# Two attention stages, dense MLPs and a capacity-limited mixture of experts

A Trainium2 kernel in raw Bass, and a series of changes to it. Each change is traced through the code, then its result is given.

Each engine runs its own queue, and semaphore counts alone order them. A first phase walks the 32 batches of 256 rows through two attention stages, an MLP and a shared expert; it also routes rows into 64 experts of 128 slots and stores them in xrows and out. A second phase, driven by each_expert, gathers the rows of each expert into one of XD = 4 buffers xg. The tensor engine turns these rows and multiplies them in PSUM, the scalar and vector engines apply the gate and the routing weight, and gpsimd adds the result into out by an indirect DMA. Rows that expert e shares with expert e + 1 are found by match against ps_row; their add goes to a spare row of out, and carried brings their value into the next expert's sum.

## The inputs

The reference program's inputs, by name, type and shape:

~~~text
x: float32 [32, 256, 256]
ctx_1024: float32 [32, 77, 256]
mask_1xSxS2_ff0: float32 [1, 256, 77]
g_xattn: float32 [2]
g_ffn: float32 [2]
L0_xattn_kernel_q: float32 [1, 1, 256, 256]
L0_xattn_kernel_k: float32 [1, 1, 256, 256]
L0_xattn_kernel_v: float32 [1, 1, 256, 256]
L0_xattn_bias_q: float32 [256]
L0_xattn_bias_k: float32 [256]
L0_xattn_bias_v: float32 [256]
L0_ffn_k0: bool [512, 1024]
L0_ffn_k1: bool [1024, 1024]
L0_ffn_k2: bool [1024, 256]
L0_ffn_s0: float32 []
L0_ffn_s1: float32 []
L0_ffn_s2: float32 []
L1_xattn_Wq: float32 [256, 256]
L1_xattn_Wkv: float32 [32, 256]
L1_xattn_Wc: float32 [256, 256]
L1_ffn_gate_w: float32 [256, 64]
L1_ffn_shared_gate_w: float32 [256, 1]
L1_ffn_shared_gate_up_w: float32 [256, 1024]
L1_ffn_shared_down_w: float32 [512, 256]
L1_ffn_expert_gate_up_w: float32 [64, 256, 256]
L1_ffn_expert_down_w: float32 [64, 128, 256]
~~~

## The kernel

This version passes the check below. Parts that the changes do not touch are left out, as marked.

~~~python
from contextlib import ExitStack
import numpy as np
import concourse.bass as bass
from concourse import mybir
F32 = mybir.dt.float32
F16 = mybir.dt.float16
BF16 = mybir.dt.bfloat16
I32 = mybir.dt.int32
U32 = mybir.dt.uint32
U8 = mybir.dt.uint8
ALU = mybir.AluOpType
ACT = mybir.ActivationFunctionType
AX = mybir.AxisListType.X
P = 128
NB, S, D = 32, 256, 256
S2 = 77
T2, C2 = S // P, D // P
F = 1024
FK = F // P
H, DH = 16, 16
HC = P // DH
HB = HC // 2
VW = DH + 1
E, IE, IS, CAP, TOPK = 64, 128, 512, 128, 8
SK = IS // P
NT = NB * S
XR = D + E
EPS = 1e-5
WS = 64.0
HS = 1.0 / 32
NEG = -1e30
XD = 4
GUESS = float(0x5F3759DF - (2 ** 23 + 2 ** 31) // 2)
def w(eng, sem, value):
    if isinstance(value, int) and value <= 0:
        return
    eng.wait_ge(sem, value)
class Many:
    def __init__(self, sem, per):
        self.sem, self.per = sem, per
    def nth(self, j, b):
        return b * self.per + j + 1
class Steps:
    def __init__(self, eng, sem, per):
        self.eng, self.sem, self.per = eng, sem, per
    def start(self, b):
        self.base, self.k = b * self.per, 0
    def did(self, ins):
        ins.then_inc(self.sem, 1)
        self.k += 1
        assert self.k <= self.per
    def wait(self):
        self.eng.wait_ge(self.sem, self.base + self.k)
    def end(self):
        assert self.k == self.per, (self.k, self.per)
def build(nc, x, ctxT, maskT, g_xattn, g_ffn, wq0, wk0, wv0, bq0, bk0, bv0, k0, k1, k2, s0, s1, s2,
          wqT1, wkvT1, wcT1, gates_w, sgu_w, sdown_w, egu_w, edown_w, out, xrows, table):
    es = ExitStack()
    with es:
        def sb(name, shape, dt=F32):
            return es.enter_context(nc.sbuf_tensor(name, shape, dt))
        def sem(name):
            return es.enter_context(nc.semaphore(name))
        def sems(name, n):
            return [sem(f"{name}{i}") for i in range(n)]
        def many(name, per):
            return Many(sem(name), per)
        bank = [es.enter_context(nc.psum_tensor(f"bank{i}", [P, 512], F32)) for i in range(2)]
        ps_lg = es.enter_context(nc.psum_tensor("ps_lg", [P, 2, 512], F32))
        ps_pt0 = es.enter_context(nc.psum_tensor("ps_pt0", [P, 512], F32))
        ps_m = es.enter_context(nc.psum_tensor("ps_m", [P, 512], F32))
        ps_tr = es.enter_context(nc.psum_tensor("ps_tr", [P, 512], F32))
        ps_yo = es.enter_context(nc.psum_tensor("ps_yo", [P, 512], F32))
        ps_pt = [ps_pt0, ps_yo]
        ps_turned = [ps_tr, ps_tr, ps_pt0, ps_tr, ps_tr]
        ps_eg = [ps_tr, ps_m]
        ps_row, ps_carried = ps_pt0, ps_yo
        def two(ap):
            return ap[:, :].rearrange("p (a n) -> p a n", a=2)
        ident = sb("ident", [P, P])
        ones16 = sb("ones16", [P, P], F16)
        before16 = sb("before16", [P, P], F16)
        row0 = sb("row0", [P, P], BF16)
        iota_k = sb("iota_k", [P, S2])
        ebase = sb("ebase", [P, E])
        headmask = sb("headmask", [P, HC])
        pad_in = sb("pad_in", [P, 1])
        threehalf = sb("threehalf", [P, T2])
        tokf = sb("tokf", [P, T2])
        toki = sb("toki", [P, T2], I32)
        sent = sb("sent", [E, CAP], I32)
        spare = sb("spare", [P, 2])
        sc = sb("sc", [P, 16])
# ... lines 94 to 104 left out
        VN = D + DH
# ... lines 106 to 213 left out
        setup_dve = sem("setup_dve")
        table_dma = sem("table_dma")
        x_in, ctx_in = sem("x_in"), sem("ctx_in")
        ln_st, ln_pool = sem("ln_st"), sem("ln_pool")
# ... lines 218 to 226 left out
        l2_rdy, x2_ok = sem("l2_rdy"), sem("x2_ok")
        pad_ok, lt_ok, sg_ok = sem("pad_ok"), sem("lt_ok"), sem("sg_ok")
        cx_ok, kr_hi = sem("cx_ok"), sem("kr_hi")
        handoff, kb_ok, ctx_hi = sem("handoff"), sem("kb_ok"), sem("ctx_hi")
# ... lines 231 to 237 left out
        wc_rdy, x3_ok = sem("wc_rdy"), sem("x3_ok")
        rt_rdy, rt_max, rt_exp, rt_dve, ch_ok = (sem(n) for n in ("rt_rdy", "rt_max", "rt_exp", "rt_dve", "ch_ok"))
        cp_rdy, pos_ev, slots_ok, scattered, xr_out = (sem(n) for n in ("cp_rdy", "pos_ev", "slots_ok", "scattered", "xr_out"))
        gu_rdy, gu_th, gu_ac, gu_dve = many("gu_rdy", 4), many("gu_th", 4), many("gu_ac", 4), sem("gu_dve")
        ac_hi, ac_lo = many("ac_hi", 4), many("ac_lo", 4)
        dn_rdy, x4_ok, x4_out, tok_ok = sem("dn_rdy"), sem("x4_ok"), sem("x4_out"), sem("tok_ok")
        e_x, e_w, e_out = sems("e_x", XD), sems("e_w", XD), sems("e_out", 2)
        ids_in, ids_f, ids_t, ids_ok, e_gid, e_aid = (
            sem(n) for n in ("ids_in", "ids_f", "ids_t", "ids_ok", "e_gid", "e_aid"))
        e_tr, e_eg, e_gu, e_th, e_ga, e_ac, e_dn, e_wt, e_y0 = (
            sem(n) for n in ("e_tr", "e_eg", "e_gu", "e_th", "e_ga", "e_ac", "e_dn", "e_wt", "e_y0"))
        e_row, e_same, e_moved, e_cr, e_y = (sem(n) for n in ("e_row", "e_same", "e_moved", "e_cr", "e_y"))
        def outs(e, u):
            return 8 * (e - u % 2) + 16
        def each_expert(eng, step, start=0):
            for e in range(start, 2 * XD):
                step(e, e % XD)
            with eng.Fori(2, E // XD - 1) as i:
                for u in range(XD):
                    step(i * XD + u, u)
            for e in range(E - XD, E):
                step(e, e % XD)
        def within(e, ahead):
            return not isinstance(e, int) or 0 <= e + ahead < E
        def fold(ap):
            return ap.rearrange("(c p) n -> p c n", p=P)
        place = [0]
        def staged(src, region=None):
            c, n = src.shape[1], src.shape[2]
            if region is None:
                region = stage[:, place[0]:place[0] + c * n]
                place[0] += c * n
            return region.rearrange("p (c n) -> p c n", c=c)
# ... lines 271 to 282 left out
        FOR_A, FOR_C, FOR_D = range(0, 5), range(5, 8), range(8, 10)
        bools = [(k0, 4), (k1, FK), (k2, FK)]
        def byte_rows(k):
            return stage_b[k][:, :].bitcast(U8).rearrange("p (c n) -> p c n", c=bools[k][1])
        block = es.enter_context(nc.Block())
        @block.sync
        def _(sp):
            def load_split(k):
                src, dst = splits[k][:2]
                sp.dma_start(dst, src).then_inc(split_in[k], 16)
            def load_bools(k):
                src, c = bools[k]
                sp.dma_start(stage_b[k][:, :].rearrange("p (c n) -> p c n", c=c),
                             src.rearrange("(c p) n -> p c n", p=P)).then_inc(bools_in[k], 16)
            def load_x(b):
                w(sp, x1_ok, b)
                sp.dma_start(x0[:, :, :], x[bass.ds(b, 1)].rearrange("o (t p) d -> p (o t) d", p=P)).then_inc(x_in, 16)
            def load_ctx(b):
                w(sp, ctx_split, b)
                sp.dma_start(ctx[:, :, :], ctxT[bass.ds(b, 1)].rearrange("o (c p) k -> p (o c) k", p=P)).then_inc(ctx_in, 16)
            def store_rows(b):
                sp.wait_ge(ch_ok, b + 1)
                sp.wait_ge(ln_nm[3], b + 1)
                sp.dma_start(xrows[bass.ds(b * S, S)].rearrange("(t p) n -> p t n", p=P), xr[:, :, :]).then_inc(xr_out, 16)
            def store_x4(b):
                sp.wait_ge(x4_ok, b + 1)
                sp.dma_start(out[bass.ds(b * S, S)].rearrange("(t p) n -> p t n", p=P), x4[:, :, :]).then_inc(x4_out, 16)
            load_x(0)
            load_ctx(0)
# ... lines 312 to 315 left out
            for dst, src in small:
                sp.dma_start(dst, src.partition_broadcast(P)).then_inc(small_dma, 16)
            sp.dma_start(bqk[:, 0, :], bq0).then_inc(small_dma, 16)
            sp.dma_start(bqk[:, 1, :], bk0).then_inc(small_dma, 16)
            sp.dma_start(mT[:, :], maskT).then_inc(small_dma, 16)
            for k in range(3):
                load_bools(k)
            for k in FOR_C:
                load_split(k)
            sp.wait_ge(consts, 1)
            sp.dma_start(table.rearrange("(e c) o -> e (c o)", c=CAP), sent[:, :]).then_inc(table_dma, 16)
            sp.wait_ge(consts2, 26)
            for k in range(3):
                sp.dma_start(out[NT + k * CAP:NT + (k + 1) * CAP], xg[0][:, 0:D]).then_inc(table_dma, 16)
            sp.wait_ge(bools_ok, 1)
            load_split(9)
            sp.wait_ge(bools_ok, 2)
            load_split(8)
            load_x(1)
# ... lines 335 to 341 left out
            load_x(4)
            with sp.Fori(3, NB - 2) as n:
                load_ctx(n + 1)
                store_x4(n - 2)
                store_rows(n - 2)
                load_x(n + 2)
            load_ctx(NB - 1)
            for b in range(NB - 4, NB):
                store_x4(b)
                store_rows(b)
            def load_weights(e, u):
                w(sp, e_dn, e - XD + 1)
                sp.dma_start(ew[u][:, 0:2, :], egu_w[bass.ds(e, 1)].rearrange("o (c p) n -> p (o c) n", p=P)).then_inc(e_w[u], 16)
                sp.dma_start(ew[u][:, 2, :], edown_w[bass.ds(e, 1)].rearrange("o p n -> p (o n)")).then_inc(e_w[u], 16)
            def load_slots():
                sp.wait_ge(scattered, 16 * T2 * TOPK * NB)
                sp.dma_start(slots_row[:, :], table.rearrange("(e c) o -> e (c o)", c=CAP)).then_inc(ids_in, 16)
            for e in range(XD):
                load_weights(e, e)
            load_slots()
            each_expert(sp, load_weights, XD)
            for par in range(2):
                sp.wait_ge(e_out[par], outs(E - 2 + par, par))
        @block.gpsimd
        def _(pool):
            g = nc.gpsimd
            g.iota(sent[:, :], pattern=[[1, CAP]], base=NT, channel_multiplier=0).then_inc(consts, 1)
            g.memset(ident[:, :], 0.0).then_inc(consts2, 1)
            g.memset(before16[:, :], 1.0).then_inc(consts2, 1)
            g.memset(row0[:, :], 1.0).then_inc(consts2, 1)
            g.memset(headmask[:, :], 1.0).then_inc(consts2, 1)
            pool.wait_ge(consts2, 4)
            g.affine_select(out=ident[:, :], in_=ident[:, :], compare_op=ALU.not_equal, fill=1.0,
                            base=0, pattern=[[-1, P]], channel_multiplier=1).then_inc(consts2, 1)
            g.affine_select(out=before16[:, :], in_=before16[:, :], compare_op=ALU.is_gt, fill=0.0,
                            base=0, pattern=[[1, P]], channel_multiplier=-1).then_inc(consts2, 1)
            g.affine_select(out=row0[:, :], in_=row0[:, :], compare_op=ALU.is_equal, fill=0.0,
                            base=0, pattern=[[0, P]], channel_multiplier=1).then_inc(consts2, 1)
            g.affine_select(out=headmask[:, :], in_=headmask[:, :], compare_op=ALU.is_ge, fill=0.0,
                            base=0, pattern=[[-DH, HC]], channel_multiplier=1).then_inc(consts2, 1)
            pool.wait_ge(consts2, 8)
            g.affine_select(out=headmask[:, :], in_=headmask[:, :], compare_op=ALU.is_gt, fill=0.0,
                            base=DH, pattern=[[DH, HC]], channel_multiplier=-1).then_inc(consts2, 1)
            g.iota(iota_k[:, :], pattern=[[1, S2]], base=0, channel_multiplier=0,
                   allow_small_or_imprecise_dtypes=True).then_inc(consts2, 1)
            g.iota(ebase[:, :], pattern=[[-CAP, E]], base=NT, channel_multiplier=0,
                   allow_small_or_imprecise_dtypes=True).then_inc(consts2, 1)
            g.iota(tokf[:, :], pattern=[[P, T2]], base=-S, channel_multiplier=1,
                   allow_small_or_imprecise_dtypes=True).then_inc(consts2, 1)
            g.iota(spare[:, :], pattern=[[CAP, 2]], base=NT + CAP, channel_multiplier=1,
                   allow_small_or_imprecise_dtypes=True).then_inc(consts2, 1)
            g.memset(ones16[:, :], 1.0).then_inc(consts2, 1)
            g.memset(pad_in[:, :], 0.0).then_inc(consts2, 1)
# ... lines 395 to 404 left out
            def plain(site):
                return g.tensor_tensor(pool_pad[:, site:site + 1], pad_in[:, :], pad_in[:, :], ALU.mult)
# ... lines 407 to 414 left out
            def take_ctx(b):
                pool.wait_ge(ctx_split, b + 1)
                w(pool, am_rdy, b)
                plain(7)
                g.tensor_copy(cx_h[:, :, :], ctx_h[:, :, 0:S2]).then_inc(cx_ok, 1)
                g.tensor_copy(cx_l[:, :, :], ctx_l[:, :, 0:S2]).then_inc(cx_ok, 1)
            def take_keys(b):
# ... lines 422 to 431 left out
                pool.wait_ge(handoff, b + 1)
                g.tensor_tensor(kb_h[:, :, :], kr_h[:, :].unsqueeze(1).to_broadcast([P, HC, S2]), hm, ALU.mult).then_inc(kb_ok, 1)
                g.tensor_tensor(kb_l[:, :, :], kr_l[:, :].unsqueeze(1).to_broadcast([P, HC, S2]), hm, ALU.mult).then_inc(kb_ok, 1)
            def scatter(b):
                pool.wait_ge(slots_ok, b + 1)
# ... lines 437 to 445 left out
            def keep_x1(b):
                pool.wait_ge(x1_ok, b + 1)
                w(pool, x2_ok, b)
                if not isinstance(b, int):
                    plain(2)
                g.tensor_copy(x1_kept[:, :, :], x1[:, :, :]).then_inc(x1_copied, 1)
# ... lines 452 to 476 left out
            def rows(n, last=False):
                take_ctx(n)
                if not last:
                    split_ctx(n + 1)
                    ln_norm(n + 1)
                take_keys(n)
# ... lines 483 to 489 left out
            rows(2)
            pool.wait_ge(table_dma, 64)
            scatter(0)
            keep_x1(3)
            with pool.Fori(3, NB - 1) as n:
                rows(n)
                scatter(n - 2)
                keep_x1(n + 1)
            rows(NB - 1, last=True)
            for b in range(NB - 3, NB):
                scatter(b)
            pool.wait_ge(xr_out, 16 * NB)
            pool.wait_ge(x4_out, 16 * NB)
            def gather(e, u):
                pool.wait_ge(e_gid, e + 1)
                w(pool, e_tr, e - XD + 1)
                w(pool, e_wt, e - XD + 1)
                if not isinstance(e, int):
                    plain(3).then_inc(pad_ok, 1)
                g.indirect_dma_start(
                    out=xg[u][:, :], out_offset=None, in_=xrows,
                    in_offset=bass.IndirectOffsetOnAxis(ap=gid[u][:, 0:1], axis=0),
                    bounds_check=NT - 1, oob_is_err=False).then_inc(e_x[u], 16)
            def add_out(e, u):
                pool.wait_ge(e_y, e + 1)
                pool.wait_ge(e_aid, e + 1)
                if within(e, -2):
                    pool.wait_ge(e_out[u % 2], outs(e, u) - 16)
                if not isinstance(e, int):
                    plain(4).then_inc(pad_ok, 1)
                g.indirect_dma_start(
                    out=out, out_offset=bass.IndirectOffsetOnAxis(ap=aid[u][:, 0:1], axis=0),
                    in_=ey[u][:, :], in_offset=None, bounds_check=NT + 3 * CAP - 1, oob_is_err=True,
                    compute_op=ALU.add).then_inc(e_out[u % 2], 16)
            g.memset(pool_pad[:, 3:5], 0.0).then_inc(pad_ok, 2)
            for e in range(XD - 1):
                gather(e, e)
            def step(e, u):
                if not isinstance(e, int):
                    pool.wait_ge(pad_ok, 2 * (e - 2 * XD + 1))
                if within(e, XD - 1):
                    gather(e + XD - 1, (u - 1) % XD)
                if within(e, -1):
                    add_out(e - 1, (u - 1) % XD)
            each_expert(pool, step)
            add_out(E - 1, (E - 1) % XD)
        @block.scalar
        def _(act):
            a = nc.scalar
            def split_high(ks):
                for k in ks:
                    src, landed, hi, lo = splits[k]
                    act.wait_ge(split_in[k], 16)
                    if hi is None:
                        for h in range(HC):
                            last = a.activation(wkr_h[:, :, h * DH:(h + 1) * DH], landed, ACT.Copy, scale=WS)
                        last.then_inc(setup_hi, 1)
                    else:
                        a.activation(hi, landed, ACT.Copy, scale=WS).then_inc(setup_hi, 1)
            split_high(FOR_A)
# ... lines 550 to 552 left out
            def ln_norm(i, b, src, dst):
                act.wait_ge(ln_cf[i], b + 1)
                for t in range(T2):
                    ins = a.activation(dst[:, t, 0:D], src[:, t, :], ACT.Identity, bias=nb[i][:, t:t + 1], scale=rs[i][:, t:t + 1])
                ins.then_inc(ln_nm[i], 1)
            def tr_high(i, b, dst):
                act.wait_ge(tr_rdy[i], b + 1)
                a.activation(dst[:, :, :], two(ps_turned[i]), ACT.Copy).then_inc(tr_hi[i], 1)
            def a_kv(b):
                act.wait_ge(kv_rdy, b + 1)
                w(act, s_rdy, b)
                w(act, handoff, b)
                for c in range(C2):
                    a.activation(kp32[:, c, :], ps_lg[:, 0, c * P:(c + 1) * P], ACT.Relu, bias=bqk[:, 1, c:c + 1], scale=1 / WS)
                a.activation(kr32[:, :], ps_lg[:, 0, 2 * P:2 * P + S2], ACT.Copy, scale=1 / WS).then_inc(kp_ev, 1)
            def a_vals(b):
                act.wait_ge(v_ev, b + 1)
                a.activation(vp32[:, :], ps_pt0[0:S2, D:VN], ACT.Copy, scale=1 / WS).then_inc(vp_ev, 1)
                w(act, sv_rdy, b)
                a.activation(v32r[:, :], v32[:, :], ACT.Relu).then_inc(vr_ev, 1)
            def a_q(b):
                act.wait_ge(q_rdy, b + 1)
                for c in range(C2):
                    ins = a.activation(q32[:, c, :], ps_lg[:, 1, c * S:(c + 1) * S], ACT.Relu, bias=bqk[:, 0, c:c + 1], scale=1 / WS)
                ins.then_inc(q_ev, 1)
            def a_s(b):
                act.wait_ge(s_rdy, b + 1)
                w(act, l_ok, b)
                a.activation(s32[:, :], ps_lg[0:S2, 0, 0:S], ACT.Relu, scale=1 / 16.0).then_inc(s_ev, 1)
            def a_sv(b):
                act.wait_ge(sv_rdy, b + 1)
                w(act, x1_ok, b)
                a.activation(o32[:, :, :], ps_lg[:, 1, :].rearrange("p (t n) -> p t n", t=T2), ACT.Relu).then_inc(sv_ev, 1)
            def b_l0(j, b):
                act.wait_ge(l0_rdy.sem, l0_rdy.nth(j, b))
                a.activation(h0_h[:, 2 * j:2 * j + 2, :], two(bank[j % 2]), ACT.Relu).then_inc(l0_hi.sem, 1)
            def b_l1(j, b):
                act.wait_ge(l1_rdy.sem, l1_rdy.nth(j, b))
                w(act, l2_rdy, b)
                a.activation(h1_h[:, 2 * j:2 * j + 2, :], two(bank[j % 2]), ACT.Relu).then_inc(l1_hi.sem, 1)
            def c_qp(b):
                act.wait_ge(qp_rdy, b + 1)
                a.activation(qp_h[:, :, :], two(ps_m), ACT.Copy, scale=1 / WS).then_inc(qp_hi, 1)
            def c_exp(r, b):
                act.wait_ge(z_ok.sem, z_ok.nth(r, b))
                if r:
                    act.wait_ge(pt_rdy.sem, pt_rdy.nth(2 * r - 1, b))
                else:
                    w(act, pt_rdy.sem, pt_rdy.nth(7, b - 1))
                a.activation(p32[:, :, :], z[:, :, :], ACT.Exp, scale=1 / float(np.sqrt(DH))).then_inc(p_ok.sem, 1)
            def c_pt(k, b):
                act.wait_ge(pt_rdy.sem, pt_rdy.nth(k, b))
                a.activation(pt_h[:, k % 2 * HB:(k % 2 + 1) * HB, :], ps_pt[k % 2][0:S2, :].rearrange("p (h n) -> p h n", h=HB),
                             ACT.Copy).then_inc(pt_hi_ok.sem, 1)
# ... lines 607 to 614 left out
            def d_gu(j, b):
                act.wait_ge(gu_rdy.sem, gu_rdy.nth(j, b))
                w(act, gu_ac.sem, gu_ac.nth(j, b - 1))
                a.activation(th[:, j, :], bank[j % 2][:, 0:S], ACT.Tanh, scale=0.5 / WS).then_inc(gu_th.sem, 1)
            def d_ac(j, b):
                act.wait_ge(gu_ac.sem, gu_ac.nth(j, b))
                w(act, dn_rdy, b)
                a.activation(ac_h[:, j, :], ac[:, j, :], ACT.Copy).then_inc(ac_hi.sem, 1)
# ... lines 623 to 701 left out
            def rows_copy(e, u):
                act.wait_ge(e_tr, e + 1)
                w(act, e_gu, e - 1)
                a.activation(eg[u % 2][:, :, :], ps_eg[u % 2][:, 0:D].rearrange("p (c n) -> p c n", c=C2), ACT.Copy).then_inc(e_eg, 1)
            def weighted(e, u):
                act.wait_ge(e_dn, e + 1)
                act.wait_ge(e_wt, e + 1)
                w(act, e_y, e - 1)
                a.activation(ey0[u % 2][:, :], ps_lg[:, u % 2, 0:D], ACT.Copy, scale=ewt[u][:, 0:1]).then_inc(e_y0, 1)
            def expert(e, u):
                if within(e, 1):
                    rows_copy(e + 1, (u + 1) % XD)
                act.wait_ge(e_gu, e + 1)
                w(act, e_ga, e - 1)
                a.activation(eth[u % 2][:, :], bank[u % 2][:, 0:P], ACT.Tanh, scale=0.5).then_inc(e_th, 1)
                if within(e, -1):
                    weighted(e - 1, (u - 1) % XD)
# ... lines 719 to 722 left out
        def _(pe):
            mm = nc.tensor.matmul
            def three(out_, parts, start=True, stop=True):
                seq = [(sh, mh) for sh, sl, mh, ml in parts] + [(sh, ml) for sh, sl, mh, ml in parts] \
                    + [(sl, mh) for sh, sl, mh, ml in parts]
                for i, (s_, m_) in enumerate(seq):
                    ins = mm(out_, s_, m_, start=(start and i == 0), stop=(stop and i == len(seq) - 1))
                return ins
            def transposes(i, b, src):
                pe.wait_ge(ln_nm[i], b + 1)
                for t in range(T2):
                    for c in range(C2):
                        ins = nc.tensor.transpose(two(ps_turned[i])[:, c, t * P:(t + 1) * P], src[:, t, c * P:(c + 1) * P], ident[:, :])
                ins.then_inc(tr_rdy[i], 1)
# ... lines 737 to 743 left out
            def a_vals(b):
                three(ps_pt0[:, 0:VN],
                      [(ctx_h[:, c, :], ctx_l[:, c, :], wv_h[:, c, :], wv_l[:, c, :]) for c in range(C2)]).then_inc(v_rdy, 1)
            def feature_major(dst, wh, wl, xh, xl):
                for m in range(C2):
                    ins = three(dst[:, m, :],
                                [(wh[:, c, m * P:(m + 1) * P], wl[:, c, m * P:(m + 1) * P], xh[:, c, :], xl[:, c, :]) for c in range(C2)])
                return ins
            def a_q(b):
                pe.wait_ge(tr_lo[0], b + 1)
                feature_major(ps_lg[:, 1, :].rearrange("p (a n) -> p a n", a=2), wq_h, wq_l, xt_h[0], xt_l[0]).then_inc(q_rdy, 1)
            def a_s(b):
                pe.wait_ge(kp_ev, b + 1)
                pe.wait_ge(q_ev, b + 1)
                for c in range(C2):
                    ins = mm(ps_lg[:, 0, 0:S], kp32[:, c, :], q32[:, c, :], start=(c == 0), stop=(c == C2 - 1))
                ins.then_inc(s_rdy, 1)
            def a_sv(b):
                pe.wait_ge(l_ok, b + 1)
                pe.wait_ge(vr_ev, b + 1)
                for t in range(T2):
                    ins = mm(ps_lg[:, 1, t * D:(t + 1) * D], l32[:, t * P:(t + 1) * P], v32r[:, :], start=True, stop=True)
                ins.then_inc(sv_rdy, 1)
# ... lines 767 to 802 left out
            def c_qp(b):
                pe.wait_ge(tr_lo[2], b + 1)
                feature_major(two(ps_m), wp_h, wp_l, xt_h[2], xt_l[2]).then_inc(qp_rdy, 1)
# ... lines 806 to 856 left out
            def c_att(b):
                pe.wait_ge(av_ev.sem, av_ev.nth(3, b))
                for t in range(T2):
                    for c in range(C2):
                        ins = nc.tensor.transpose(two(ps_tr)[:, c, t * P:(t + 1) * P], att[:, t, c * P:(c + 1) * P], ident[:, :])
                ins.then_inc(tr_rdy[4], 1)
            def token_major(dst, xh, xl, wh, wl, kk):
                for t in range(T2):
                    tt = slice(t * P, (t + 1) * P)
                    ins = three(dst[:, t, :], [(xh[:, c, tt], xl[:, c, tt], wh[:, c, :], wl[:, c, :]) for c in range(kk)])
                return ins
            def c_wc(b):
                pe.wait_ge(tr_lo[4], b + 1)
                token_major(two(ps_m), at_h, at_l, wc_h, wc_l, C2).then_inc(wc_rdy, 1)
            def d_route(b):
                pe.wait_ge(tr_lo[3], b + 1)
                pe.wait_ge(pt_lo_ok.sem, pt_lo_ok.nth(6, b))
                token_major(ps_pt0[:, 0:T2 * (E + 1)].rearrange("p (t n) -> p t n", t=T2),
                            xt_h[3], xt_l[3], gw_h, gw_l, C2).then_inc(rt_rdy, 1)
# ... lines 876 to 961 left out
            def second(n, c, m, d):
# ... lines 963 to 992 left out
                if m is not None:
                    if c is not None:
                        pe.wait_ge(tr_lo[3], c + 1)
                    else:
                        pe.wait_ge(tr_lo[0], m + 1)
                    transposes(1, m, xn[1])
# ... lines 999 to 1011 left out
            second(1, 0, 2, None)
            first(2, 1, 3, 0)
            second(2, 1, 3, 0)
            with pe.Fori(3, NB - 1) as n:
                first(n, n - 1, n + 1, n - 2)
                second(n, n - 1, n + 1, n - 2)
            first(NB - 1, NB - 2, None, NB - 3)
            second(NB - 1, NB - 2, None, NB - 3)
            first(None, NB - 1, None, NB - 2)
            second(None, NB - 1, None, NB - 2)
            first(None, None, None, NB - 1)
            pe.wait_ge(x4_ok, NB)
            pe.wait_ge(tr_lo[3], NB)
            pe.wait_ge(pos_ev, NB)
            pe.wait_ge(gu_ac.sem, gu_ac.nth(3, NB - 1))
            pe.wait_ge(ids_f, 2)
            nc.tensor.transpose(ps_yo[:, 0:E], slots_f[:, :], ident[0:E, 0:E]).then_inc(ids_t, 1)
            def rows_turned(e, u):
                pe.wait_ge(e_x[u], (e - u) * (16 // XD) + 16)
                w(pe, e_eg, e - 1)
                for c in range(C2):
                    ins = nc.tensor.transpose(ps_eg[u % 2][:, c * P:(c + 1) * P], xg[u][:, c * P:(c + 1) * P], ident[:, :])
                ins.then_inc(e_tr, 1)
            def ids_across(e, u):
                if within(e, -1) and isinstance(e, int):
                    w(pe, e_same, e - 1)
                for half in (slots_h, slots_l):
                    ins = mm(ps_row[:, 0:CAP], ident16[:, bass.ds(e, 1)].to_broadcast([P, P]), half[:, :],
                             start=(half is slots_h), stop=(half is slots_l))
                ins.then_inc(e_row, 1)
            def gate_up(e, u):
                pe.wait_ge(e_eg, e + 1)
                pe.wait_ge(e_w[u], (e - u) * (32 // XD) + 32)
                w(pe, e_ac, e - 1)
                for g_ in range(2):
                    for c in range(C2):
                        ins = mm(bank[u % 2][:, g_ * P:(g_ + 1) * P], ew[u][:, c, g_ * IE:(g_ + 1) * IE], eg[u % 2][:, c, :],
                                 start=(c == 0), stop=(c == C2 - 1))
                ins.then_inc(e_gu, 1)
            def down(e, u):
                pe.wait_ge(e_ac, e + 1)
                w(pe, e_y0, e - 1)
                mm(ps_lg[:, u % 2, 0:D], eac[u % 2][:, :], ew[u][:, 2, :], start=True, stop=True).then_inc(e_dn, 1)
            def carried(e, u):
                pe.wait_ge(e_same, e + 1 if within(e, 1) else e)
                pe.wait_ge(e_y, e)
                mm(ps_carried[:, 0:D], same[u % 2][:, :], ey[(u - 1) % XD][:, :], start=True, stop=True).then_inc(e_cr, 1)
            def expert(e, u):
                if within(e, 1):
                    rows_turned(e + 1, (u + 1) % XD)
                gate_up(e, u)
                if within(e, -1):
                    down(e - 1, (u - 1) % XD)
                if within(e, -2):
                    carried(e - 1, (u - 1) % XD)
                if within(e, 1):
                    ids_across(e + 1, (u + 1) % XD)
            rows_turned(0, 0)
            pe.wait_ge(ids_f, 4)
            pe.wait_ge(ids_ok, 1)
            each_expert(pe, expert)
            down(E - 1, (E - 1) % XD)
            carried(E - 1, (E - 1) % XD)
        @block.vector
        def _(dve):
            v = nc.vector
            ln_chain = [Steps(dve, ln_dve[i], 10 if i else 3) for i in range(4)]
            def plain(site):
                v.memset(dve_pad[:, site:site + 1], 0.0)
            cch = Steps(dve, c_dve, 5)
            rch = Steps(dve, rt_dve, 11)
            def split_low(ks):
                for k in ks:
                    src, landed, hi, lo = splits[k]
                    dve.wait_ge(setup_hi, k + 1)
                    if hi is None:
# ... lines 1088 to 1090 left out
                        last.then_inc(setup_lo, 1)
                    else:
                        v.scalar_tensor_tensor(lo, landed, WS, hi, ALU.mult, ALU.subtract).then_inc(setup_lo, 1)
            setup = Steps(dve, setup_dve, 13)
            def do(ins):
                setup.did(ins)
# ... lines 1097 to 1170 left out
            def ln_first(b):
                ln_sums(0, b, x0, x_in, 16)
                ln_guess(0)
            def tr_low(i, b, lo, hi):
                dve.wait_ge(tr_hi[i], b + 1)
                v.tensor_tensor(lo[:, :, :], two(ps_turned[i]), hi[:, :, :], ALU.subtract).then_inc(tr_lo[i], 1)
            def a_v(b):
                dve.wait_ge(v_rdy, b + 1)
                w(dve, vr_ev, b)
                v.scalar_tensor_tensor(v32[:, :], ps_pt0[0:S2, 0:D], 1 / WS, bv[0:S2, :], ALU.mult, ALU.add).then_inc(v_ev, 1)
            def a_l(b):
                dve.wait_ge(s_ev, b + 1)
                w(dve, sv_rdy, b)
                v.tensor_tensor(l32[:, :], s32[:, :], mT[:, :], ALU.add).then_inc(l_ok, 1)
            def a_x1(b):
                dve.wait_ge(sv_ev, b + 1)
                w(dve, x1_copied, b)
                w(dve, ln_nm[1], b)
                v.scalar_tensor_tensor(x1[:, :, :], o32[:, :, :], G0X, x0[:, :, :], ALU.mult, ALU.add).then_inc(x1_ok, 1)
            def b_lo(hi, lo, hh, hl, j, b):
                dve.wait_ge(hi.sem, hi.nth(j, b))
                v.scalar_tensor_tensor(hl[:, 2 * j:2 * j + 2, :], two(bank[j % 2]), 0.0, hh[:, 2 * j:2 * j + 2, :],
                                       ALU.max, ALU.subtract).then_inc(lo.sem, 1)
            def b_l0(j, b):
                b_lo(l0_hi, l0_lo, h0_h, h0_l, j, b)
            def b_l1(j, b):
                b_lo(l1_hi, l1_lo, h1_h, h1_l, j, b)
            def b_x2(b):
                dve.wait_ge(l2_rdy, b + 1)
                dve.wait_ge(x1_copied, b + 1)
                w(dve, x3_ok, b)
                w(dve, ln_nm[2], b)
                v.scalar_tensor_tensor(x2[:, :, :], two(ps_yo), F0, x1_kept[:, :, :], ALU.mult, ALU.add).then_inc(x2_ok, 1)
            def c_qp(b):
                dve.wait_ge(qp_hi, b + 1)
                v.scalar_tensor_tensor(qp_l[:, :, :], two(ps_m), 1 / WS, qp_h[:, :, :], ALU.mult, ALU.subtract).then_inc(qp_lo, 1)
# ... lines 1207 to 1224 left out
            def c_counts(b):
                dve.wait_ge(cnt_rdy, b + 1)
                v.tensor_scalar(mrow[:, :, :], ps_tr[:, 2 * P:2 * P + S2].unsqueeze(1).to_broadcast([P, HB, S2]),
                                0.0, NEG, ALU.is_equal, ALU.mult).then_inc(mrow_ok, 1)
                cch.did(v.tensor_copy(cnt[:, :], ps_tr[0:S2, 3 * P:3 * P + 1]))
                cch.wait()
# ... lines 1231 to 1250 left out
            def c_pt(k, b):
                dve.wait_ge(pt_hi_ok.sem, pt_hi_ok.nth(k, b))
                hh = slice(k % 2 * HB, (k % 2 + 1) * HB)
                v.tensor_tensor(pt_l[:, hh, :], ps_pt[k % 2][0:S2, :].rearrange("p (h n) -> p h n", h=HB),
                                pt_h[:, hh, :], ALU.subtract).then_inc(pt_lo_ok.sem, 1)
            def c_norm(r, b):
# ... lines 1257 to 1261 left out
                v.tensor_tensor(att[:, t, c * P:(c + 1) * P].rearrange("p (h n) -> p h n", n=DH), av[:, :, 0:DH],
                                rden[:, :].unsqueeze(2).to_broadcast([P, HC, DH]), ALU.mult).then_inc(av_ev.sem, 1)
            def c_x3(b):
                dve.wait_ge(wc_rdy, b + 1)
                w(dve, x4_ok, b)
                v.scalar_tensor_tensor(x3[:, :, :], two(ps_m), G1X, x2[:, :, :], ALU.mult, ALU.add).then_inc(x3_ok, 1)
            def d_max(b):
                dve.wait_ge(rt_rdy, b + 1)
# ... lines 1270 to 1296 left out
            def d_pos(b):
                dve.wait_ge(cp_rdy, b + 1)
                rch.did(v.tensor_tensor(pos[:, :, :], ps_tr[:, 0:T2 * E].rearrange("p (t e) -> p t e", t=T2),
                                        carry[:, :].unsqueeze(1).to_broadcast([P, T2, E]), ALU.add))
                rch.wait()
                v.tensor_tensor(carry[:, :], ps_tr[:, T2 * E:(T2 + 1) * E], carry[:, :], ALU.add).then_inc(pos_ev, 1)
            def d_slots(b):
                w(dve, scattered, 16 * T2 * TOPK * b)
# ... lines 1305 to 1315 left out
                v.tensor_copy(toki[:, :], tokf[:, :]).then_inc(tok_ok, 1)
                v.tensor_scalar(slot[:, :, :], v8[:, :, :], -1.0, float(NT), ALU.mult, ALU.add).then_inc(slots_ok, 1)
                rch.end()
            def d_gu(j, b):
                dve.wait_ge(gu_th.sem, gu_th.nth(j, b))
                two_ = two(bank[j % 2])
                v.scalar_tensor_tensor(ga[:, j, :], th[:, j, :], 1.0, two_[:, 0, :], ALU.add, ALU.mult).then_inc(gu_dve, 1)
                dve.wait_ge(gu_dve, 4 * b + j + 1)
                v.scalar_tensor_tensor(ac[:, j, :], ga[:, j, :], 0.5 / (WS * WS), two_[:, 1, :], ALU.mult, ALU.mult).then_inc(gu_ac.sem, 1)
            def d_ac(j, b):
                dve.wait_ge(ac_hi.sem, ac_hi.nth(j, b))
                v.tensor_tensor(ac_l[:, j, :], ac[:, j, :], ac_h[:, j, :], ALU.subtract).then_inc(ac_lo.sem, 1)
            def d_x4(b):
                dve.wait_ge(dn_rdy, b + 1)
                w(dve, x4_out, 16 * b)
                v.tensor_scalar(sgc[:, :], sgt[:, :], 1.0, G1F, ALU.add, ALU.mult).then_inc(sg_ok, 1)
                dve.wait_ge(sg_ok, b + 1)
                for t in range(T2):
# ... lines 1334 to 1445 left out
            second(2, 1, 3, 0)
            with dve.Fori(3, NB - 1) as n:
                first(n, n - 1, n + 1, n - 2)
                second(n, n - 1, n + 1, n - 2)
# ... lines 1450 to 1453 left out
            first(None, None, None, NB - 1)
            v.tensor_copy(ident16[:, :], ident[:, :])
            v.memset(slots_h[:, :], 0.0)
            v.memset(slots_l[:, :], 0.0).then_inc(ids_f, 1)
            dve.wait_ge(ids_in, 16)
            v.tensor_copy(slots_f[:, :], slots_row[:, :]).then_inc(ids_f, 1)
            dve.wait_ge(ids_f, 1)
            v.tensor_copy(slots_h[0:E, :], slots_row[:, :]).then_inc(ids_f, 1)
            dve.wait_ge(ids_f, 3)
            v.tensor_tensor(slots_l[0:E, :], slots_f[:, :], slots_h[0:E, :], ALU.subtract).then_inc(ids_f, 1)
            dve.wait_ge(ids_t, 1)
            v.tensor_copy(ids[:, :], ps_yo[:, 0:E])
            v.tensor_copy(idsf[:, :], ps_yo[:, 0:E]).then_inc(ids_ok, 1)
            dve.wait_ge(ids_ok, 1)
            def gather_ids(e, u):
                w(dve, e_tr, e - XD + 1)
                v.tensor_copy(gid[u][:, :], ids[:, bass.ds(e, 1)]).then_inc(e_gid, 1)
            def match(e, u):
                dve.wait_ge(e_row, e)
                w(dve, e_cr, e - 2)
                v.tensor_scalar(same[u % 2][:, :], ps_row[:, 0:CAP], idsf[:, bass.ds(e - 1, 1)], None, ALU.is_equal).then_inc(e_same, 1)
            def weight(e, u):
                dve.wait_ge(e_tr, e + 1)
                v.tensor_scalar(ewt[u][:, :], xg[u][:, bass.ds(D + e, 1)], sc[:, 7:8], None, ALU.mult).then_inc(e_wt, 1)
            def targets(e, u):
                dve.wait_ge(e_same, e + 1)
                v.tensor_reduce(moved[u % 2][:, :], same[(u + 1) % 2][:, :], AX, ALU.max).then_inc(e_moved, 1)
                if within(e, -XD):
                    dve.wait_ge(e_out[u % 2], outs(e, u) - 32)
                dve.wait_ge(e_moved, e + 1)
                v.tensor_scalar(aid[u][:, :], moved[u % 2][:, :], spare[:, u % 2:u % 2 + 1], idsf[:, bass.ds(e, 1)], ALU.mult, ALU.max).then_inc(e_aid, 1)
            def summed(e, u):
                dve.wait_ge(e_y0, e + 1)
                if within(e, -XD):
                    dve.wait_ge(e_out[u % 2], outs(e, u) - 32)
                if within(e, -1):
                    dve.wait_ge(e_cr, e)
                    v.tensor_tensor(ey[u][:, :], ey0[u % 2][:, :], ps_carried[:, 0:D], ALU.add).then_inc(e_y, 1)
                else:
                    v.tensor_copy(ey[u][:, :], ey0[u % 2][:, :]).then_inc(e_y, 1)
            def expert(e, u):
                if within(e, -1):
                    match(e, u)
                if within(e, XD - 1):
                    gather_ids(e + XD - 1, (u - 1) % XD)
                if within(e, 1):
                    weight(e + 1, (u + 1) % XD)
                if within(e, -1):
                    targets(e - 1, (u - 1) % XD)
                dve.wait_ge(e_th, e + 1)
                v.scalar_tensor_tensor(ega[u % 2][:, :], eth[u % 2][:, :], 1.0, bank[u % 2][:, 0:P], ALU.add, ALU.mult).then_inc(e_ga, 1)
                dve.wait_ge(e_ga, e + 1)
                v.scalar_tensor_tensor(eac[u % 2][:, :], ega[u % 2][:, :], 0.5, bank[u % 2][:, P:2 * P], ALU.mult, ALU.mult).then_inc(e_ac, 1)
                if within(e, -1):
                    summed(e - 1, (u - 1) % XD)
            for e in range(XD - 1):
# ... lines 1510 to 1515 left out
def kernel(**inputs):
    from concourse import bacc as _bacc
    from concourse.bass_utils import run_bass_kernel_spmd as _run
    a = {k: np.asarray(v) for k, v in inputs.items()}
    f = {
# ... lines 1521 to 1535 left out
    for name, v in f.items():
        v = np.ascontiguousarray(v)
        arrays[f"in_{name}"] = v
        args.append(nc.dram_tensor(f"in_{name}", v.shape, mybir.dt.from_np(v.dtype), kind="ExternalInput").ap())
    out = nc.dram_tensor("out_0", [NT + 3 * CAP, D], F32, kind="ExternalOutput").ap()
    xrows = nc.dram_tensor("xrows", [NT, XR], F32, kind="Internal").ap()
    table = nc.dram_tensor("table", [E * CAP, 1], I32, kind="Internal").ap()
# ... lines 1543 to 1546 left out
~~~

## The check

Each version is built for the chip and then run in the instruction-level simulator with its race detector on. The run must end, and the outputs must be finite and agree with the reference within bounds. A version can fail by a data race (a PSUM bank conflict among them), a semaphore race, a deadlock, NaN or inf, wrong values, a read of memory that it has not written, or a refusal by the build. The simulator fills memory that was never written with NaN and refuses most reads of bytes that still belong to an earlier tile.

## Change 1, to the kernel above

~~~diff
--- before.py
+++ after.py
@@ -250,9 +250,9 @@
         def outs(e, u):
             return 8 * (e - u % 2) + 16
         def each_expert(eng, step, start=0):
-            for e in range(start, 2 * XD):
-                step(e, e % XD)
-            with eng.Fori(2, E // XD - 1) as i:
+            for e in range(start, XD):
+                step(e, e)
+            with eng.Fori(1, E // XD - 1) as i:
                 for u in range(XD):
                     step(i * XD + u, u)
             for e in range(E - XD, E):
@@ -526,7 +526,7 @@
                 gather(e, e)
             def step(e, u):
                 if not isinstance(e, int):
-                    pool.wait_ge(pad_ok, 2 * (e - 2 * XD + 1))
+                    pool.wait_ge(pad_ok, 2 * (e - XD + 1))
                 if within(e, XD - 1):
                     gather(e + XD - 1, (u - 1) % XD)
                 if within(e, -1):
~~~

The change peels XD experts instead of 2 * XD ahead of the loop in each_expert, starts the Fori at 1, and moves the base of step's pad_ok threshold to match. Two things are to be checked: whether the pad_ok count that step waits for equals the increments issued before each loop step, and whether the e_out thresholds in targets, summed and add_out are right for the experts now run in the loop.

`g.memset(pool_pad[:, 3:5], 0.0).then_inc(pad_ok, 2)` brings pad_ok to 2. In integer calls neither gather nor add_out runs plain. A loop step calls `gather(e + XD - 1, (u - 1) % XD)` and `add_out(e - 1, (u - 1) % XD)`, each adding 1. Before step e, counted from 4, the increments issued are 2 + 2 * (e - 4), and `2 * (e - XD + 1)` is the same number: 2 at e = 4, 4 at e = 5. The wait needs only earlier writes.

outs adds 16 per expert of one parity. Step 4 calls targets and summed for expert 3, where within is now true: 8 * 2 + 16 - 32 is 0, which passes. Expert 4 gets 48 - 32 = 16, the add of expert 0 that used aid[0] and ey[0]. add_out of expert 3 waits for 32 - 16 = 16 on e_out[1], the add of expert 1. All three thresholds are right.

Loop calls of ids_across skip their own e_same wait, but carried(e - 1) ahead of them waits for e_same at e, so match(e) has read ps_row.

Verdict: it passes the check.

Result: the version passed the check.

## Change 2, on top of change 1

~~~diff
--- before.py
+++ after.py
@@ -74,7 +74,7 @@
         ps_pt = [ps_pt0, ps_yo]
         ps_turned = [ps_tr, ps_tr, ps_pt0, ps_tr, ps_tr]
         ps_eg = [ps_tr, ps_m]
-        ps_row, ps_carried = ps_pt0, ps_yo
+        ps_row = [ps_pt0, ps_yo]
         def two(ap):
             return ap[:, :].rearrange("p (a n) -> p a n", a=2)
         ident = sb("ident", [P, P])
@@ -1029,14 +1029,13 @@
             def rows_turned(e, u):
                 pe.wait_ge(e_x[u], (e - u) * (16 // XD) + 16)
                 w(pe, e_eg, e - 1)
+                w(pe, e_same, e - 2)
                 for c in range(C2):
                     ins = nc.tensor.transpose(ps_eg[u % 2][:, c * P:(c + 1) * P], xg[u][:, c * P:(c + 1) * P], ident[:, :])
                 ins.then_inc(e_tr, 1)
             def ids_across(e, u):
-                if within(e, -1) and isinstance(e, int):
-                    w(pe, e_same, e - 1)
                 for half in (slots_h, slots_l):
-                    ins = mm(ps_row[:, 0:CAP], ident16[:, bass.ds(e, 1)].to_broadcast([P, P]), half[:, :],
+                    ins = mm(ps_row[u % 2][:, 0:CAP], ident16[:, bass.ds(e, 1)].to_broadcast([P, P]), half[:, :],
                              start=(half is slots_h), stop=(half is slots_l))
                 ins.then_inc(e_row, 1)
             def gate_up(e, u):
@@ -1053,19 +1052,18 @@
                 w(pe, e_y0, e - 1)
                 mm(ps_lg[:, u % 2, 0:D], eac[u % 2][:, :], ew[u][:, 2, :], start=True, stop=True).then_inc(e_dn, 1)
             def carried(e, u):
-                pe.wait_ge(e_same, e + 1 if within(e, 1) else e)
+                pe.wait_ge(e_same, e)
                 pe.wait_ge(e_y, e)
-                mm(ps_carried[:, 0:D], same[u % 2][:, :], ey[(u - 1) % XD][:, :], start=True, stop=True).then_inc(e_cr, 1)
+                mm(ps_lg[:, u % 2, D:2 * D], same[u % 2][:, :], ey[(u - 1) % XD][:, :], start=True, stop=True).then_inc(e_cr, 1)
             def expert(e, u):
                 if within(e, 1):
                     rows_turned(e + 1, (u + 1) % XD)
+                    ids_across(e + 1, (u + 1) % XD)
                 gate_up(e, u)
                 if within(e, -1):
                     down(e - 1, (u - 1) % XD)
                 if within(e, -2):
                     carried(e - 1, (u - 1) % XD)
-                if within(e, 1):
-                    ids_across(e + 1, (u + 1) % XD)
             rows_turned(0, 0)
             pe.wait_ge(ids_f, 4)
             pe.wait_ge(ids_ok, 1)
@@ -1471,7 +1469,7 @@
             def match(e, u):
                 dve.wait_ge(e_row, e)
                 w(dve, e_cr, e - 2)
-                v.tensor_scalar(same[u % 2][:, :], ps_row[:, 0:CAP], idsf[:, bass.ds(e - 1, 1)], None, ALU.is_equal).then_inc(e_same, 1)
+                v.tensor_scalar(same[u % 2][:, :], ps_row[u % 2][:, 0:CAP], idsf[:, bass.ds(e - 1, 1)], None, ALU.is_equal).then_inc(e_same, 1)
             def weight(e, u):
                 dve.wait_ge(e_tr, e + 1)
                 v.tensor_scalar(ewt[u][:, :], xg[u][:, bass.ds(D + e, 1)], sc[:, 7:8], None, ALU.mult).then_inc(e_wt, 1)
@@ -1488,7 +1486,7 @@
                     dve.wait_ge(e_out[u % 2], outs(e, u) - 32)
                 if within(e, -1):
                     dve.wait_ge(e_cr, e)
-                    v.tensor_tensor(ey[u][:, :], ey0[u % 2][:, :], ps_carried[:, 0:D], ALU.add).then_inc(e_y, 1)
+                    v.tensor_tensor(ey[u][:, :], ey0[u % 2][:, :], ps_lg[:, u % 2, D:2 * D], ALU.add).then_inc(e_y, 1)
                 else:
                     v.tensor_copy(ey[u][:, :], ey0[u % 2][:, :]).then_inc(e_y, 1)
             def expert(e, u):
~~~

The change alternates ps_row between two banks, issues ids_across earlier behind a new e_same wait, and moves the carried product into ps_lg. Two things are to be checked: whether the e_same wait in rows_turned keeps ids_across from overwriting ps_row[u % 2] before match reads it, and whether carried's write to ps_lg[:, u % 2, D:2 * D] never overlaps weighted's read of that bank.

Before ids_across(e), the last write to `ps_row[u % 2]` in this phase is that of expert e - 2. match(e - 2) reads it and raises e_same to e - 2. `w(pe, e_same, e - 2)` stands in rows_turned(e), which is called directly ahead of ids_across(e). For e = 1 and 2 the wait drops out, and each bank is then written as ps_row for the first time. This place holds.

ps_lg is `[P, 2, 512]` in F32, so `ps_lg[:, 1, :]` is 2048 bytes per partition, one bank. In expert(2) the tensor engine issues down(1) into columns 0:256, then carried(1) into columns 256:512. carried(1) waits for e_same at 1 and e_y at 1. weighted(1) on the scalar engine reads columns 0:256 after e_dn at 2 and e_wt at 2.

e_y at 1 comes from summed(0), whose only wait is for e_y0 at 1, raised by weighted(0). carried(1) awaits no e_y0, and weighted(1) awaits no e_cr. The Trainium skill's page "PSUM — Partial Sum Buffer" says that two engines on one bank and quadrant collide even at disjoint columns. This read and write are unordered and race.

Verdict: it fails with a data race.

Result: the version failed with a data race.

~~~text
PsumBankConflict: PSUM bank conflict (core 0): Activation READ(ps_lg) and the earlier PE WRITE(ps_lg) both use PSUM bank 3, partitions 0-31, and nothing orders them: the earlier instruction is PE instruction #17342 and engine Activation is only synchronized with PE instructions through #17341. Two engines may not access one 2048-byte PSUM bank within the same 32-partition quadrant at the same time, reads included and whether or not their bytes overlap (here partitions 0-127 on PE and 0-127 on Activation): the bank is one single-ported RAM per partition and the hardware does not arbitrate. On trn2 the NEFF runs to completion and NRT reports TRAINIUM_NC_ERROR_TYPE_PSUM_COLLISION (NRT_EXEC_COMPLETED_WITH_ERR, code 1004), a colliding read can return corrupted data and a colliding Activation or DVE write is mostly dropped; measured for every pairing of a PE write, an Activation read or write and a DVE read or write in one block, clean across quadrants and across banks. Order the two with a semaphore wait, or put them on different banks. (neuron-cc's scheduler fences such pairs, in a pass concourse does not run; Tile serializes the accesses to each PSUM bank.)
[cut]
~~~

## Change 3, to the kernel above

~~~diff
--- before.py
+++ after.py
@@ -1024,8 +1024,8 @@
             pe.wait_ge(tr_lo[3], NB)
             pe.wait_ge(pos_ev, NB)
             pe.wait_ge(gu_ac.sem, gu_ac.nth(3, NB - 1))
-            pe.wait_ge(ids_f, 2)
-            nc.tensor.transpose(ps_yo[:, 0:E], slots_f[:, :], ident[0:E, 0:E]).then_inc(ids_t, 1)
+            pe.wait_ge(ids_f, 1)
+            nc.tensor.transpose(ps_yo[:, 0:E], slots_f[0:E, :], ident[0:E, 0:E]).then_inc(ids_t, 1)
             def rows_turned(e, u):
                 pe.wait_ge(e_x[u], (e - u) * (16 // XD) + 16)
                 w(pe, e_eg, e - 1)
~~~

The change lowers the ids_f count awaited before the slots_f transpose from 2 to 1 and slices its input to slots_f[0:E, :]. Two things are to be checked: whether ids_f reaching 1 guarantees that the vector engine's copy into slots_f has finished, and whether slots_f[0:E, :] supplies every row that ps_yo[:, 0:E] needs for ids and idsf.

On the vector engine `v.memset(slots_l[:, :], 0.0).then_inc(ids_f, 1)` takes ids_f to 1. Behind it stand `dve.wait_ge(ids_in, 16)` and then `v.tensor_copy(slots_f[:, :], slots_row[:, :]).then_inc(ids_f, 1)`, which takes it to 2. A count of 1 therefore reports the memset and nothing about slots_f.

The tensor engine's other waits there, on x4_ok, tr_lo[3], pos_ev and gu_ac, belong to the row phase; none follows load_slots, which itself waits for 16 * 2 * 8 * 32 = 8192 on scattered. The transpose can read slots_f while the table is still on its way. The copy then writes slots_f after waiting for ids_in alone, which the tensor engine does not raise. No line orders that read against that write, in either direction, so they race on slots_f.

For the slice, `v.tensor_tensor(slots_l[0:E, :], slots_f[:, :], slots_h[0:E, :], ALU.subtract)` pairs all of slots_f with E = 64 rows. `slots_f[0:E, :]` names the same rows and fills all 64 columns of ps_yo[:, 0:E], so the slice is harmless.

Verdict: it fails with a data race.

Result: the version failed with a data race.

~~~text
RaceCondition: Single-core race (core 0)
WRITE(slots_f) without proper synchronization with prior op READ(slots_f) which is PE instruction #17313, but this WRITE is only synchronized with PE instructions through #17312.
Prior Instruction I-5165 :  PE Matmult wait:S[ids_f]>=1 out=[dt.float32@ps_yo_set:[[512, 128], [1, 64]]] in=[dt.float32@ident_set:[[128, 64], [1, 64]], dt.float32@slots_f_set:[[128, 64], [1, 128]]] start_tensor_calc=True stop_tensor_calc=True is_transpose=True tile_size=(64, 128) tile_position=(0, 0)  update:S[ids_t]++1
Current Instruction I-7183 : DVE TensorCopy wait:S[ids_in]>=16 out=[dt.float32@slots_f_set:[[128, 64], [1, 128]]] in=[dt.int32@slots_row_set:[[128, 64], [1, 128]]]  update:S[ids_f]++1
~~~

## Change 4, on top of change 1

~~~diff
--- before.py
+++ after.py
@@ -1029,6 +1029,7 @@
             def rows_turned(e, u):
                 pe.wait_ge(e_x[u], (e - u) * (16 // XD) + 16)
                 w(pe, e_eg, e - 1)
+                w(pe, e_same, e - 2)
                 for c in range(C2):
                     ins = nc.tensor.transpose(ps_eg[u % 2][:, c * P:(c + 1) * P], xg[u][:, c * P:(c + 1) * P], ident[:, :])
                 ins.then_inc(e_tr, 1)
~~~

The change adds a wait on e_same at e - 2 to rows_turned, ahead of the transposes into ps_eg. Two things are to be checked: whether the match that raises e_same to that count needs no tensor-engine work queued behind the wait, and whether the threshold is right both for the peeled experts and for the loop's first pass.

In expert(e), rows_turned(e + 1) waits for e_same at e - 1, which match(e - 1) raises. match(e - 1) waits for e_row at e - 1 and e_cr at e - 3. ids_across(e - 1) and carried(e - 3) both stand in the tensor engine's expert(e - 2), ahead of the wait. The vector engine comes to that match from its own expert(e - 2), whose weight(e - 1), e_th wait and summed(e - 3) need rows_turned(e - 1), gate_up(e - 2), down(e - 3) and carried(e - 3), also in the tensor engine's expert(e - 2). Nothing needed is queued behind the wait, so no circle forms.

For the peeled experts, rows_turned(0), (1) and (2) give -2, -1 and 0, which w drops. rows_turned(3) waits for 1, a count ids_across(2) has already awaited in expert(1). rows_turned(4) waits for 2, awaited by carried(1) in expert(2).

The loop's first pass, expert(4), waits for 3 in rows_turned(5), and carried(2) in expert(3) awaited 3. Later passes match: carried(e - 2) awaited e - 1. The last call, rows_turned(63), asks for 61 of 63 matches.

Verdict: it passes the check.

Result: the version passed the check.
